# A change to a kernel

A Trainium2 kernel in raw Bass. Each change is traced through the code before it is run; then its result is given, and at the end why.

## The inputs

From the reference program:

~~~python
kernel_name = 'mk_recurrent_d1_jaxref_r4_5c5fb3'
~~~

The reference program's inputs, by name, type and shape:

~~~text
L0_attn_x: float32 [32, 512, 256]
L0_attn_x_proj_w: float32 [64, 256]
L0_attn_dt_proj_w: float32 [256, 32]
L0_attn_dt_proj_b: float32 [256]
L0_attn_A_log: float32 [256, 16]
L0_attn_D: float32 [256]
L0_attn_x_proj_b_w: float32 [64, 256]
L0_attn_dt_proj_b_w: float32 [256, 32]
L0_attn_dt_proj_b_b: float32 [256]
L0_attn_A_b_log: float32 [256, 16]
L0_attn_D_b: float32 [256]
L0_ffn_Wp1: float32 [256, 128]
L0_ffn_bp1: float32 [128]
L0_ffn_Wp2: float32 [128, 8]
L0_ffn_bp2: float32 [8]
L0_ffn_W1: float32 [8, 256, 512]
L0_ffn_b1: float32 [8, 512]
L0_ffn_W2: float32 [8, 512, 256]
L0_ffn_b2: float32 [8, 256]
L0_ffn_Wo: float32 [256, 256]
L0_ffn_bo: float32 [256]
~~~

## The kernel

This version passes the check below. Parts that the changes do not touch are left out, as marked.

~~~python
import concourse.bass as bass
from concourse import mybir
from contextlib import ExitStack
def mamba_moe_block(nc, x, xw_f, dtw_f, dtb_f, alog_f, d_f, xw_b, dtw_b, dtb_b, alog_b, d_b,
                    wp1, bp1, wp2, bp2, w1, b1, w2, b2, wo, bo,
                    w2o_dram, bias_dram, out):
    f32, bf16, u32 = mybir.dt.float32, mybir.dt.bfloat16, mybir.dt.uint32
    f32r = mybir.dt.float32r
    ALU, ACT = mybir.AluOpType, mybir.ActivationFunctionType
    NB, T, D = x.shape
    P = 128
    DT = D // P
    C = T // P
    N = alog_f.shape[1]
    R = dtw_f.shape[1]
    NE, _, F = w1.shape
    FT = F // P
    STEPS = 2 * N
    UNITS = 13
    RING = 4
    AHEAD = 4
    LEAD = 3
    UNIT_BANK = (1, 0, 1, 0, 1, 0, 1, 0, 1, 0, 1, 1, 0)
    EPS = 1e-5
    LN_SLACK = 7e-8
    SQ_SCALE, SQ_SHIFT, SQ_REST = 3 ** -0.5, -(3 ** 0.5) / 4, 13 / 16
    ctx = ExitStack()
    with ctx:
        def sb(name, shape, dt=f32):
            return ctx.enter_context(nc.sbuf_tensor(name, shape, dt))
        def pb(name):
            return ctx.enter_context(nc.psum_tensor(name, [P, T], f32))
        def sem(name):
            return ctx.enter_context(nc.semaphore(name))
# ... lines 35 to 41 left out
        wx = sb("wx", [P, DT, P])
# ... lines 43 to 49 left out
        diag_d = sb("diag_d", [P, DT, P])
# ... lines 51 to 82 left out
        mv = sb("mv", [P, C, 2])
        lnv = sb("lnv", [P, C])
        rs = sb("rs", [P, C])
        nwt = sb("nwt", [P, 2, C])
        shift = sb("shift", [P, C])
        xn = sb("xn", [P, C, D])
        xnT = sb("xnT", [P, DT, T])
        high = sb("high", [P, T], f32r)
        low = sb("low", [P, T], f32r)
        dbc = sb("dbc", [P, 2, 2, T], f32r)
        ex = sb("ex", [P, 2, DT, T])
        poly = sb("poly", [P, 2, DT, T])
        lg = sb("lg", [P, 2, DT, T])
        delta = sb("delta", [P, 2, 2, DT, T])
        dx = sb("dx", [P, 2, 2, DT, T])
        w1_sb = sb("w1_sb", [P, DT, F])
        w2o_sb = sb("w2o_sb", [P, FT, D])
        b1_sb = sb("b1_sb", [P, FT])
        bias3 = sb("bias3", [3, D], bf16)
        hT = sb("hT", [P, FT, T])
        zz = sb("zz", [P, C, D])
        gate = sb("gate", [P, C, D])
# ... lines 105 to 111 left out
        og = sb("og", [P, C, D])
# ... lines 113 to 117 left out
        yps = [pb("y0"), pb("y1")]
        fps = [pb("front0"), pb("front1")]
# ... lines 120 to 129 left out
        s_pf, s_hid = sem("front_bank_full"), sem("hidden_copied")
        s_hi, s_lo = sem("high_done"), sem("low_done")
        s_abs, s_relu, s_ex, s_sq, s_lg = (sem(n) for n in ("abs_done", "relu_done", "ex_done", "square_done", "lg_done"))
        s_poly, s_min, s_delta, s_dx = (sem(n) for n in ("poly_done", "log1p_done", "delta_done", "dx_done"))
# ... lines 134 to 142 left out
        s_skip = sem("skip_done")
        s_yev, s_y = sem("y_copied"), sem("y_tokens")
        s_passed = sem("wait_passed")
        s_yg, s_out, s_store = sem("yg_done"), sem("out_done"), sem("stored")
        def wait(eng, s, value):
            if not isinstance(value, int) or value > 0:
                eng.wait_ge(s, value)
        def wait_alone(eng, s, value):
            if not isinstance(value, int) or value > 0:
                eng.wait_ge(s, value)
                eng.sem_inc(s_passed, 1)
        def rows(body):
            def run(eng):
                for par in range(2):
                    body(par, par, False)
                if NB > 4:
                    with eng.Fori(1, NB // 2 - 1) as i:
                        for par in range(2):
                            body(i * 2 + par, par, False)
                for par in range(2):
                    body(NB - 2 + par, par, par == 1)
            return run
        x_rows = x.rearrange("b (p c) d -> b p (c d)", c=C)
        out_rows = out.rearrange("b (p c) d -> b p (c d)", c=C)
        w1_v = w1.rearrange("e (k p) f -> e p k f", p=P)
        w2_v = w2.rearrange("e (k p) d -> e p k d", p=P)
        b1_v = b1.rearrange("e (k p) -> e p k", p=P)
        w2o_v = w2o_dram.rearrange("e (k p) d -> e p k d", p=P)
        def one(view, row):
            return view[row] if isinstance(row, int) else view[bass.ds(row, 1)].squeeze(0)
        block = ctx.enter_context(nc.Block())
        @block.sync
        def _(sp):
            sp.dma_start(wo_sb[:, :, :], wo.rearrange("(k p) n -> p k n", p=P)).then_inc(s_wo, 16)
            for e in range(2):
# ... lines 178 to 190 left out
            for g, (bias, al, dd) in enumerate(((dtb_f, alog_f, d_f), (dtb_b, alog_b, d_b))):
                sp.dma_start(dtb[:, g, :], bias.rearrange("(k p) -> p k", p=P), allow_slow_non_contiguous=True).then_inc(s_wload, 16)
                sp.dma_start(alog[:, g, :, :], al.rearrange("(k p) n -> p k n", p=P)).then_inc(s_wload, 16)
                sp.dma_start(dskip[:, g, :], dd.rearrange("(k p) -> p k", p=P), allow_slow_non_contiguous=True).then_inc(s_wload, 16)
# ... lines 195 to 198 left out
            def store_w2o(i, a):
                wait_alone(sp, s_w2oc, i * 4 + 2 * a + 2)
                sp.dma_start(one(w2o_v, i * 2 - 2 + a), w2o_st[a][:, :, :]).then_inc(s_w2st[a], 16)
# ... lines 202 to 216 left out
            def load_expert(row):
                wait_alone(sp, s_pf, row * UNITS)
                wait_alone(sp, s_gelu, row)
                sel = sp.value_load(expert_row[0:1, row:row + 1] if isinstance(row, int) else expert_row[0:1, bass.ds(row, 1)],
                                    min_val=0, max_val=NE - 1)
                sp.dma_start(w1_sb[:, :, :], one(w1_v, sel)).then_inc(s_w, 16)
                sp.dma_start(w2o_sb[:, :, :], one(w2o_v, sel)).then_inc(s_w, 16)
                sp.dma_start(b1_sb[:, :], one(b1_v, sel), allow_slow_non_contiguous=True).then_inc(s_w, 16)
                sp.dma_start(bias3[:, :], one(bias_dram, sel)).then_inc(s_w, 16)
            def load_x(row):
                wait_alone(sp, s_xn, row * C)
                sp.dma_start(xin[:, :, :].rearrange("p c d -> p (c d)"), one(x_rows, row)).then_inc(s_x, 16)
            def store(row):
                wait_alone(sp, s_out, row + 1)
                sp.dma_start(one(out_rows, row), og[:, :, :].rearrange("p c d -> p (c d)")).then_inc(s_store, 16)
            def load_residual(row):
                wait_alone(sp, s_out, row)
                sp.dma_start(xres[:, :, :].rearrange("p c d -> p (c d)"), one(x_rows, row)).then_inc(s_xr, 16)
            def move_bc(row, par):
                wait_alone(sp, s_bps, (row - 1) * STEPS)
                wait_alone(sp, s_cps, (row - 1) * STEPS)
                wait_alone(sp, s_lo, row + 1)
                for g in range(2):
                    for a, part in enumerate((high, low)):
                        sp.dma_start(dbc[64 * a:64 * a + 64, par, g, :].bitcast(f32),
                                     part[64 * g:64 * g + 64, :].bitcast(f32)).then_inc(s_dbc, 16)
            load_expert(0)
            move_bc(0, 0)
            def body(row, par, last):
                if not last:
                    load_x(row + 1)
                    load_expert(row + 1)
                if isinstance(row, int) and row == 0:
                    load_residual(row)
                else:
                    store(row - 1)
                    load_residual(row)
                if not last:
                    move_bc(row + 1, 1 - par)
# ... lines 256 to 259 left out
        def _(pool):
            nc.gpsimd.memset(ident[:, :], 0.0).then_inc(s_ident0, 1)
            nc.gpsimd.memset(ones_row[:, :], 1.0).then_inc(s_const, 1)
            nc.gpsimd.memset(eps[:, :], EPS).then_inc(s_const, 1)
            nc.gpsimd.memset(sq_shift[:, :], SQ_SHIFT).then_inc(s_const, 1)
            nc.gpsimd.memset(ones3[:, :], 1.0).then_inc(s_const, 1)
            nc.gpsimd.memset(dtw_raw[:, :, :, :], 0.0).then_inc(s_dtz, 1)
            pool.wait_ge(s_ident0, 1)
            nc.gpsimd.affine_select(out=ident[:, :], in_=ident[:, :], compare_op=ALU.not_equal, fill=1.0, base=0,
                                    pattern=[[-1, P]], channel_multiplier=1).then_inc(s_ident, 1)
            def step_x(row, par, g):
                pool.wait_ge(s_delta, row * 2 + g + 1)
                pool.wait_ge(s_xnT, row * 2 + 2)
                wait(pool, s_bx, (row - 1) * STEPS)
                nc.gpsimd.tensor_tensor(dx[:, par, g, :, :], delta[:, par, g, :, :], xnT[:, :, :], ALU.mult).then_inc(s_dx, 1)
            def polynomial(row, g):
                pool.wait_ge(s_quad, row * 2 + g + 1)
                nc.gpsimd.tensor_tensor(poly[:, g, :, :], poly[:, g, :, :], ex[:, g, :, :], ALU.mult).then_inc(s_poly, 1)
            def times_b(row, par, s):
                g = s // N
                pool.wait_ge(s_bsb, row * STEPS + s + 1)
                if s % N == 0:
                    pool.wait_ge(s_dx, row * 2 + g + 1)
                wait(pool, s_scan, row * 2 * STEPS + 2 * (s - RING) + 2)
                nc.gpsimd.tensor_tensor(bx[:, s % RING, :, :], dx[:, par, g, :, :],
                                        b_sb[:, s % RING, :].unsqueeze(1).broadcast_to([P, DT, T]),
                                        ALU.mult).then_inc(s_bx, 1)
            def residual(row):
                pool.wait_ge(s_yg, row * 2 + 2)
                pool.wait_ge(s_xr, row * 16 + 16)
                nc.gpsimd.tensor_tensor(og[:, :, :], og[:, :, :], xres[:, :, :], ALU.add).then_inc(s_out, 1)
            for g in range(2):
                polynomial(0, g)
            for g in range(2):
                step_x(0, 0, g)
            def body(row, par, last):
                for s in range(STEPS):
                    times_b(row, par, s)
                    if not last and s in (22, 24):
                        polynomial(row + 1, (s - 22) // 2)
                    if not last and s in (26, 29):
                        step_x(row + 1, 1 - par, (s - 26) // 3)
                    if s == 9 and not (isinstance(row, int) and row == 0):
                        residual(row - 1)
            rows(body)(pool)
            residual(NB - 1)
        @block.scalar
        def _(act):
            A = nc.scalar.activation
            exp_ln = "natural_log_exp_and_others"
            act.preload_act_table_set(exp_ln)
            def normalise_scale(row):
                act.wait_ge(s_mv, row * C + C)
                wait(act, s_shift, row)
                A(lnv[:, :], mv[:, :, 1], ACT.Ln, bias=eps[:, :]).then_inc(s_ln, 1)
                act.wait_ge(s_ln, row + 1)
                A(rs[:, :], lnv[:, :], ACT.Exp, scale=-0.5).then_inc(s_rs, 1)
            def normalise(row):
                act.wait_ge(s_shift, row + 1)
                wait(act, s_zz, row * 2)
                for c in range(C):
                    A(xn[:, c, :], xin[:, c, :], ACT.Identity, scale=rs[:, c:c + 1], bias=shift[:, c:c + 1]).then_inc(s_xn, 1)
            def copy_xnT(row, k):
                act.wait_ge(s_pf, row * UNITS + k + 1)
                if k == 0:
                    wait(act, s_skip, row * DT)
                    wait(act, s_dx, row * 2)
                A(xnT[:, k, :].rearrange("p (q c) -> p c q", c=C), fps[UNIT_BANK[k]][:, :].rearrange("p (c q) -> p c q", c=C),
                  ACT.Copy).then_inc(s_xnT, 1)
            def high_part(row):
                act.wait_ge(s_pf, row * UNITS + 3)
                wait(act, s_dbc, row * 64)
                A(high[:, :], fps[UNIT_BANK[2]][:, :], ACT.Copy).then_inc(s_hi, 1)
            def absolute(row, par, q):
                g, k = q // DT, q % DT
                act.wait_ge(s_pf, row * UNITS + 5 + q)
                wait(act, s_poly, (row - 1) * 2 + g + 1)
                bank = fps[UNIT_BANK[4 + q]]
                A(ex[:, g, k, :], bank[:, :], ACT.Abs, bias=dtb[:, g, k:k + 1]).then_inc(s_abs, 1)
                wait(act, s_dx, (row - 1) * 2)
                wait(act, s_decay, (row - 1) * 2 * STEPS)
                A(delta[:, par, g, k, :], bank[:, :], ACT.Relu, bias=dtb[:, g, k:k + 1]).then_inc(s_relu, 1)
            def exp_abs(row, g):
                act.wait_ge(s_abs, row * 4 + 2 * g + 2)
                A(ex[:, g, :, :], ex[:, g, :, :], ACT.Exp, scale=-1.0).then_inc(s_ex, 1)
            def log_one_plus(row, g):
                act.wait_ge(s_ex, row * 2 + g + 1)
                wait(act, s_delta, (row - 1) * 2 + g + 1)
                A(lg[:, g, :, :], ex[:, g, :, :], ACT.Ln, bias=1.0).then_inc(s_lg, 1)
            def square(row, g):
                act.wait_ge(s_ex, row * 2 + g + 1)
                wait(act, s_min, (row - 1) * 2 + g + 1)
                A(poly[:, g, :, :], ex[:, g, :, :], ACT.Square, scale=SQ_SCALE, bias=sq_shift[:, :]).then_inc(s_sq, 1)
            def hidden(row, j):
                u = 3 if j == 0 else 7 + j
                act.wait_ge(s_pf, row * UNITS + u + 1)
                if j == 0:
                    act.wait_ge(s_w, row * 64 + 64)
                A(hT[:, j, :], fps[UNIT_BANK[u]][:, :], ACT.Identity, bias=b1_sb[:, j:j + 1]).then_inc(s_hid, 1)
            def gelu(row):
                act.wait_ge(s_hid, row * FT + FT)
                A(hT[:, :, :], hT[:, :, :], ACT.Gelu).then_inc(s_gelu, 1)
            def silu(row):
                act.wait_ge(s_zz, row * 2 + 2)
                wait(act, s_yg, row * 2)
                A(gate[:, :, :], zz[:, :, :], ACT.Silu).then_inc(s_gate, 1)
            def front(row, par, s):
                if s == 1:
                    normalise_scale(row)
                if s == 4:
                    normalise(row)
                if s in (7, 8):
                    copy_xnT(row, s - 7)
                if s == 11:
                    high_part(row)
                if s in (15, 16, 17, 18):
                    absolute(row, par, s - 15)
                if s in (17, 19):
                    exp_abs(row, (s - 17) // 2)
                if s in (18, 20):
                    square(row, (s - 18) // 2)
                if s in (19, 21):
                    log_one_plus(row, (s - 19) // 2)
                if s in (13, 20, 22, 24):
                    hidden(row, max(0, (s - 18) // 2))
                if s == 25:
                    gelu(row)
            act.wait_ge(s_const, 4)
            act.wait_ge(s_rv, 2)
            A(xl_ln[:, :], xl_mv[:, 1:2], ACT.Ln, bias=eps[0:NB, :]).then_inc(s_ra, 1)
            act.wait_ge(s_ra, 1)
            A(xl_rs[:, :], xl_ln[:, :], ACT.Exp, scale=-0.5).then_inc(s_ra, 1)
            act.wait_ge(s_rv, 3)
            A(xnl[:, :], xl[:, :], ACT.Identity, scale=xl_rs[:, :], bias=xl_shift[:, :]).then_inc(s_ra, 1)
            for s in range(5):
                front(0, 0, s)
# ... lines 396 to 405 left out
            act.wait_ge(s_rp, 2)
            A(hA[:, :], router_ps[:, 256:256 + NB], ACT.Gelu, bias=bp1_sb[:, :]).then_inc(s_ra, 1)
            act.preload_act_table_set(exp_ln)
            act.wait_ge(s_wload, 13 * 16)
# ... lines 410 to 413 left out
            act.wait_ge(s_rv, 6)
            A(lexp[:, :], router_ps[0:NB, 384:384 + NE], ACT.Exp, bias=lneg[:, :], accum_out=lsum[:, :]).then_inc(s_ra, 1)
            def copy_b(row, s):
                act.wait_ge(s_bps, row * STEPS + s + 1)
                wait(act, s_bx, row * STEPS + s - RING + 1)
                A(b_sb[:, s % RING, :], bps[s % 2][:, :], ACT.Copy).then_inc(s_bsb, 1)
            def copy_y(row):
                act.wait_ge(s_red, row * STEPS + STEPS)
                wait(act, s_y, row * 2)
                for k in range(2):
                    A(ysb[:, k, :], yps[k][:, :], ACT.Copy).then_inc(s_yev, 1)
            for s in range(9, STEPS):
                front(0, 0, s)
            act.preload_act_table_set(exp_ln)
            def make_decay(row, par, s):
                g, n = s // N, s % N
                for k in range(DT):
                    if n == 0:
                        act.wait_ge(s_delta, row * 2 + g + 1)
                    wait(act, s_scan, row * 2 * STEPS + 2 * (s - RING) + k + 1)
                    A(decay[:, s % RING, k, :], delta[:, par, g, k, :], ACT.Exp, scale=rate[:, g, k, n:n + 1]).then_inc(s_decay, 1)
            act.wait_ge(s_rate, 1)
            for s in range(LEAD):
# ... lines 437 to 439 left out
            def body(row, par, last):
                for s in range(STEPS):
                    if s + LEAD < STEPS:
                        make_decay(row, par, s + LEAD)
                    elif not last:
                        make_decay(row + 1, 1 - par, s + LEAD - STEPS)
                    if s == 1 and not (isinstance(row, int) and row == 0):
                        copy_y(row - 1)
                    if s + AHEAD - 1 < STEPS:
                        copy_b(row, s + AHEAD - 1)
                    elif not last:
                        copy_b(row + 1, s + AHEAD - 1 - STEPS)
                    if not last:
                        front(row + 1, 1 - par, s)
                    if s == 25:
                        silu(row)
                        act.preload_act_table_set(exp_ln)
            rows(body)(act)
            copy_y(NB - 1)
        @block.vector
        def _(dve):
            V = nc.vector
# ... lines 462 to 467 left out
            dve.wait_ge(s_ra, 2)
            V.scalar_tensor_tensor(xl_nwt[:, 0:1], xl_mv[:, 1:2], EPS, xl_rs[:, :], ALU.add, ALU.mult).then_inc(s_xnwt, 1)
            dve.wait_ge(s_xnwt, 1)
            V.scalar_tensor_tensor(xl_nwt[:, 1:2], xl_nwt[:, 0:1], -0.5, xl_rs[:, :], ALU.mult, ALU.mult).then_inc(s_xnwt, 1)
            dve.wait_ge(s_xnwt, 2)
            V.scalar_tensor_tensor(xl_rs[:, :], xl_nwt[:, 1:2], 1.5, xl_rs[:, :], ALU.add, ALU.mult).then_inc(s_xnwt, 1)
            dve.wait_ge(s_xnwt, 3)
            V.scalar_tensor_tensor(xl_shift[:, :], xl_mv[:, 0:1], -1.0, xl_rs[:, :], ALU.mult, ALU.mult).then_inc(s_rv, 1)
            def mean_variance(row):
                dve.wait_ge(s_x, row * 16 + 16)
                wait(dve, s_shift, row)
                for c in range(C):
                    V.bn_stats(stats[:, c, :], xin[:, c, :]).then_inc(s_bn, 1)
                wait_alone(dve, s_bn, row * C + C)
                for c in range(C):
                    V.bn_aggr(mv[:, c, :], stats[:, c, :]).then_inc(s_mv, 1)
            def shift_of(row):
                dve.wait_ge(s_rs, row + 1)
                wait(dve, s_xn, row * C)
                V.scalar_tensor_tensor(nwt[:, 0, :], mv[:, :, 1], EPS, rs[:, :], ALU.add, ALU.mult).then_inc(s_nwt, 1)
                dve.wait_ge(s_nwt, row * 3 + 1)
                V.scalar_tensor_tensor(nwt[:, 1, :], nwt[:, 0, :], -0.5, rs[:, :], ALU.mult, ALU.mult).then_inc(s_nwt, 1)
                dve.wait_ge(s_nwt, row * 3 + 2)
                V.scalar_tensor_tensor(rs[:, :], nwt[:, 1, :], 1.5, rs[:, :], ALU.add, ALU.mult).then_inc(s_nwt, 1)
                dve.wait_ge(s_nwt, row * 3 + 3)
                V.scalar_tensor_tensor(shift[:, :], mv[:, :, 0], -1.0, rs[:, :], ALU.mult, ALU.mult).then_inc(s_shift, 1)
            def low_part(row):
                dve.wait_ge(s_hi, row + 1)
                V.tensor_tensor(low[:, :], fps[UNIT_BANK[2]][:, :], high[:, :], ALU.subtract).then_inc(s_lo, 1)
            def quadratic(row, g):
                dve.wait_ge(s_sq, row * 2 + g + 1)
                V.tensor_scalar(poly[:, g, :, :], poly[:, g, :, :], SQ_REST, None, ALU.add).then_inc(s_quad, 1)
            def log1p(row, g):
                dve.wait_ge(s_lg, row * 2 + g + 1)
                dve.wait_ge(s_poly, row * 2 + g + 1)
                V.scalar_tensor_tensor(lg[:, g, :, :], lg[:, g, :, :], LN_SLACK, poly[:, g, :, :],
                                       ALU.add, ALU.min).then_inc(s_min, 1)
            def step_size(row, par, g):
                dve.wait_ge(s_min, row * 2 + g + 1)
                dve.wait_ge(s_relu, row * 4 + 2 * g + 2)
                V.tensor_tensor(delta[:, par, g, :, :], lg[:, g, :, :], delta[:, par, g, :, :], ALU.add).then_inc(s_delta, 1)
            def gate_input(row, v):
                dve.wait_ge(s_pf, row * UNITS + 12 + v)
                if v == 0:
                    wait(dve, s_gate, row)
                V.scalar_tensor_tensor(zz[:, 2 * v:2 * v + 2, :], fps[UNIT_BANK[11 + v]][:, :].rearrange("p (c d) -> p c d", c=2), 0.3,
                                       xn[:, 2 * v:2 * v + 2, :], ALU.mult, ALU.add).then_inc(s_zz, 1)
            def front(row, par, s):
                if s == 0:
                    mean_variance(row)
                if s == 2:
                    shift_of(row)
                if s == 11:
                    low_part(row)
                if s in (19, 21):
                    quadratic(row, (s - 19) // 2)
                if s in (22, 24):
                    log1p(row, (s - 22) // 2)
                if s in (23, 25):
                    step_size(row, par, (s - 23) // 2)
                if s == 31:
                    gate_input(row, 0)
            def output(row, par, v):
                dve.wait_ge(s_y, row * 2 + v + 1)
                dve.wait_ge(s_gate, row + 1)
                wait(dve, s_store, row * 16)
                V.tensor_tensor(og[:, 2 * v:2 * v + 2, :], fps[1 - v][:, :].rearrange("p (c d) -> p c d", c=2), gate[:, 2 * v:2 * v + 2, :], ALU.mult).then_inc(s_yg, 1)
            def times_c(row, s):
                dve.wait_ge(s_scan, row * 2 * STEPS + 2 * s + 2)
                dve.wait_ge(s_cps, row * STEPS + s + 1)
                wait(dve, s_red, row * STEPS + s - RING + 1)
                V.tensor_tensor(hc[:, s % RING, :, :], hs[:, s % 2, :, :],
                                cps[s % 2][:, :].unsqueeze(1).broadcast_to([P, DT, T]), ALU.mult).then_inc(s_hc, 1)
            def scan(row, s, k):
                g = s // N
                u = slice(None) if g == 0 else slice(None, None, -1)
                dve.wait_ge(s_bx, row * STEPS + s + 1)
                dve.wait_ge(s_decay, row * 2 * STEPS + 2 * s + k + 1)
                wait(dve, s_hc, row * STEPS + s - 1)
                V.tensor_tensor_scan(hs[:, s % 2, k, u], decay[:, s % RING, k, u], bx[:, s % RING, k, u], 0.0,
                                     ALU.mult, ALU.add).then_inc(s_scan, 1)
            for s in range(4):
                front(0, 0, s)
# ... lines 551 to 557 left out
            dve.wait_ge(s_wT, 1)
            V.tensor_copy(wx[:, :, :], wx_ps[:, 0:2 * P].rearrange("p (k m) -> p k m", k=DT)).then_inc(s_wev, 1)
            dtw_sum = dtw_ps[:, :].rearrange("r (g k m) -> r g k m", g=2, k=DT)
            V.tensor_copy(dtw_high[:, :, :, :], dtw_sum).then_inc(s_wev, 1)
# ... lines 562 to 565 left out
            for k in range(DT):
                V.tensor_scalar(diag_d[:, k, :], ident[:, :], dsum[:, k:k + 1], None, ALU.mult).then_inc(s_wev, 1)
            dve.wait_ge(s_rp, 3)
            V.max(lmax[:, :], router_ps[0:NB, 384:384 + NE]).then_inc(s_rv, 1)
            dve.wait_ge(s_rv, 5)
            V.tensor_scalar(lneg[:, :], lmax[:, 0:1], -1.0, None, ALU.mult).then_inc(s_rv, 1)
            dve.wait_ge(s_ra, 5)
            V.reciprocal(lrec[:, :], lsum[:, :]).then_inc(s_rv, 1)
            dve.wait_ge(s_rv, 7)
            V.tensor_scalar(probs[:, :], lexp[:, :], lrec[:, 0:1], None, ALU.mult).then_inc(s_rv, 1)
            dve.wait_ge(s_rv, 8)
            V.max(pmax[:, :], probs[:, :]).then_inc(s_rv, 1)
            dve.wait_ge(s_rv, 9)
            V.max_index(pidx[:, :], pmax[:, :], probs[:, :]).then_inc(s_rv, 1)
            dve.wait_ge(s_aexp, 1)
            V.tensor_scalar(rate[:, :, :, :].rearrange("p a k n -> p (a k n)"), rate[:, :, :, :].rearrange("p a k n -> p (a k n)"),
                            -1.0, None, ALU.mult).then_inc(s_rate, 1)
            dve.wait_ge(s_bias, 1)
            bias_sum = bias_ps[0:NE, 0:D]
# ... lines 585 to 595 left out
            def body(row, par, last):
                for s in range(STEPS):
                    scan(row, s, 0)
                    if s:
                        times_c(row, s - 1)
                    scan(row, s, 1)
                    if s == 3:
                        gate_input(row, 1)
                    if s in (4, 5) and not (isinstance(row, int) and row == 0):
                        output(row - 1, 1 - par, s - 4)
                    if not last:
                        front(row + 1, 1 - par, s)
                times_c(row, STEPS - 1)
            rows(body)(dve)
            for v in range(2):
                output(NB - 1, 1, v)
        @block.tensor
        def _(pe):
            M = nc.tensor.matmul
            pe.wait_ge(s_ident, 1)
            pe.wait_ge(s_wo, 16)
            with pe.Fori(1, NE // 2 + 1) as i:
                for a in range(2):
                    pe.wait_ge(s_w2[a], i * 16)
                    for h in range(2):
                        for j in range(2):
                            for k in range(DT):
                                ins = nc.tensor.transpose(w2T_ps[h][:, (j * DT + k) * P:(j * DT + k + 1) * P],
                                                          w2_in[a][:, 2 * h + j, k * P:(k + 1) * P], ident[:, :])
                        ins.then_inc(s_w2T, 1)
                    for h in range(2):
                        pe.wait_ge(s_w2Tc, i * 4 + (2 * a + h - 3))
                        pe.wait_ge(s_w2oc, i * 4 + (2 * a + h - 3))
                        for j in range(2):
                            for k in range(DT):
                                ins = M(w2o_ps[a][h][:, j * D:(j + 1) * D], w2T[:, 2 * h + j, k, :], wo_sb[:, k, :],
                                        start=(k == 0), stop=(k == DT - 1))
                        ins.then_inc(s_w2o, 1)
            def unit(row, u):
                if u < 2:
                    wait(pe, s_yg, (row - 1) * 2 - 1 + u)
                elif u < 4:
                    pe.wait_ge(s_xnT, row * 2 + u - 1)
                elif u == 4:
                    pe.wait_ge(s_lo, row + 1)
                elif u == 5:
                    pe.wait_ge(s_hid, row * FT + 1)
                elif u < 10:
                    pe.wait_ge(s_relu, row * 4 + u - 5)
                else:
                    pe.wait_ge(s_hid, row * FT + (2, 4, 3)[u - 10])
                return fps[UNIT_BANK[u]]
            def transpose_xn(row, k):
                bank = unit(row, k)
                pe.wait_ge(s_xn, row * C + C)
                for c in range(C):
                    ins = nc.tensor.transpose(bank[:, c * P:(c + 1) * P], xn[:, c, k * P:(k + 1) * P], ident[:, :])
                ins.then_inc(s_pf, 1)
            def project(row, k):
                if k == 0:
                    unit(row, 2)
                    pe.wait_ge(s_xnT, row * 2 + 2)
                ins = M(fps[UNIT_BANK[2]][:, :], wx[:, k, :], xnT[:, k, :], start=(k == 0), stop=(k == DT - 1))
                if k == DT - 1:
                    ins.then_inc(s_pf, 1)
            def expand_delta(row, par, q):
                g, k = q // DT, q % DT
                bank = unit(row, 4 + q)
                if q == 0:
                    pe.wait_ge(s_dbc, row * 64 + 64)
                M(bank[:, :], dtw_high[:, g, k, :], dbc[:, par, g, :], start=True, stop=False)
                M(bank[:, :], dtw_low[:, g, k, :], dbc[:, par, g, :], start=False, stop=True).then_inc(s_pf, 1)
            def ffn_in(row, j, k):
                u = 3 if j == 0 else 7 + j
                if k == 0:
                    unit(row, u)
                    pe.wait_ge(s_w, row * 64 + 64)
                ins = M(fps[UNIT_BANK[u]][:, :], w1_sb[:, k, j * P:(j + 1) * P], xnT[:, k, :], start=(k == 0), stop=(k == DT - 1))
                if k == DT - 1:
                    ins.then_inc(s_pf, 1)
            def ffn_out(row, part):
                v, h, half = part // 4, part // 2 % 2, part % 2
                c, to = 2 * v + h, fps[UNIT_BANK[11 + v]][:, h * D:(h + 1) * D]
                if part % 4 == 0:
                    unit(row, 11 + v)
                    pe.wait_ge(s_gelu, row + 1)
                for j in range(half * 2, half * 2 + 2):
                    M(to, hT[:, j, :].rearrange("p (q c) -> p c q", c=C)[:, c, :], w2o_sb[:, j, :], start=(j == 0), stop=False)
                if half:
                    ins = M(to, ones3[:, :], bias3[:, :], start=False, stop=True)
                    if h:
                        ins.then_inc(s_pf, 1)
            def front(row, par, s):
                if s in (5, 6):
                    transpose_xn(row, s - 5)
                if s in (8, 9):
                    project(row, s - 8)
                if s in (10, 11):
                    ffn_in(row, 0, s - 10)
                if 13 <= s < 17:
                    expand_delta(row, par, s - 13)
                if 17 <= s < 23:
                    ffn_in(row, (s - 15) // 2, (s - 15) % 2)
                if s >= 27:
                    ffn_out(row, s - 27)
            def broadcast_b(row, par, s):
                wait(pe, s_bsb, row * STEPS + s - 1)
                g, n = s // N, s % N
                M(bps[s % 2][:, :], selector[:, n:n + 1].broadcast_to([P, P]), dbc[:, par, g, :], start=True, stop=True).then_inc(s_bps, 1)
            def broadcast_c(row, par, s):
                wait(pe, s_hc, row * STEPS + s - 1)
                g, n = s // N, s % N
                M(cps[s % 2][:, :], selector[:, N + n:N + n + 1].broadcast_to([P, P]), dbc[:, par, g, :], start=True, stop=True).then_inc(s_cps, 1)
            def skip_term(row, k):
                M(yps[k][:, :], diag_d[:, k, :], xnT[:, k, :], start=False, stop=False).then_inc(s_skip, 1)
            def add_state(row, s):
                if s == 0:
                    wait(pe, s_yev, row * 2)
                pe.wait_ge(s_hc, row * STEPS + s + 1)
                for k in range(DT):
                    ins = M(yps[k][:, :], ident[:, :], hc[:, s % RING, k, :], start=(s == 0), stop=(s == STEPS - 1))
                ins.then_inc(s_red, 1)
            def tokens_of_y(row, v, last_front):
                pe.wait_ge(s_zz, last_front * 2 + 1 + v)
                pe.wait_ge(s_yev, row * 2 + 2)
                for h in range(2):
                    for k in range(DT):
                        to = fps[1 - v][:, h * D + k * P:h * D + (k + 1) * P]
                        ins = nc.tensor.transpose(to, ysb[:, k, :].rearrange("p (q c) -> p c q", c=C)[:, 2 * v + h, :], ident[:, :])
                ins.then_inc(s_y, 1)
            pe.wait_ge(s_ra, 3)
            pe.wait_ge(s_w2oc, 2 * NE + 4)
            for k in range(DT):
                ins = nc.tensor.transpose(router_ps[:, k * NB:(k + 1) * NB], xnl[:, k * P:(k + 1) * P], ident[0:NB, 0:NB])
            ins.then_inc(s_rp, 1)
            pe.wait_ge(s_wload, 13 * 16)
            for k in range(DT):
                nc.tensor.transpose(wx_ps[:, k * P:(k + 1) * P], xw_raw[:, k * P:(k + 1) * P], ident[:, :])
            for g in range(2):
                for k in range(DT):
                    ins = nc.tensor.transpose(dtw_ps[:, (2 * g + k) * P:(2 * g + k + 1) * P], dtw_raw[:, g, k, :], ident[:, :])
            ins.then_inc(s_wT, 1)
            pe.wait_ge(s_rload, 5 * 16)
            pe.wait_ge(s_rv, 4)
            for k in range(DT):
                ins = M(router_ps[:, 256:256 + NB], wp1_sb[:, k, :], xlT[:, k, :], start=(k == 0), stop=(k == DT - 1))
            ins.then_inc(s_rp, 1)
            for s in (5, 6):
                front(0, 0, s)
            pe.wait_ge(s_b2T, 32)
            for k in range(DT):
                M(bias_ps[0:NE, 0:D], b2T[:, k, :], wo_sb[:, k, :], start=(k == 0), stop=False)
            M(bias_ps[0:NE, 0:D], ones_row[:, 0:NE], bo_row[:, :], start=False, stop=True).then_inc(s_bias, 1)
            pe.wait_ge(s_ra, 4)
            M(router_ps[0:NB, 384:384 + NE], hA[:, :], wp2_sb[:, :], start=True, stop=False)
            M(router_ps[0:NB, 384:384 + NE], ones_row[:, 0:NB], bp2_row[:, :], start=False, stop=True).then_inc(s_rp, 1)
            pe.wait_ge(s_sel, 1)
            pe.wait_ge(s_wev, 6)
# ... lines 754 to 759 left out
            def body(row, par, last):
                for s in range(STEPS):
                    if s + 1 < STEPS:
                        broadcast_c(row, par, s + 1)
                    elif not last:
                        broadcast_c(row + 1, 1 - par, 0)
                    if s + AHEAD < STEPS:
                        broadcast_b(row, par, s + AHEAD)
                    elif not last:
                        broadcast_b(row + 1, 1 - par, s + AHEAD - STEPS)
                    if s < 3:
                        ffn_out(row, 5 + s)
                    if s in (2, 3) and not (isinstance(row, int) and row == 0):
                        tokens_of_y(row - 1, s - 2, row)
                    if not last:
                        front(row + 1, 1 - par, s)
                    add_state(row, s)
                    if s < DT:
                        skip_term(row, s)
            rows(body)(pe)
            for v in range(2):
                tokens_of_y(NB - 1, v, NB - 1)
_INS = ["L0_attn_x", "L0_attn_x_proj_w", "L0_attn_dt_proj_w", "L0_attn_dt_proj_b", "L0_attn_A_log", "L0_attn_D",
        "L0_attn_x_proj_b_w", "L0_attn_dt_proj_b_w", "L0_attn_dt_proj_b_b", "L0_attn_A_b_log", "L0_attn_D_b",
        "L0_ffn_Wp1", "L0_ffn_bp1", "L0_ffn_Wp2", "L0_ffn_bp2", "L0_ffn_W1", "L0_ffn_b1", "L0_ffn_W2", "L0_ffn_b2",
        "L0_ffn_Wo", "L0_ffn_bo"]
def kernel(**inputs):
# ... lines 787 to 791 left out
    for name in _INS:
        a = _np.ascontiguousarray(inputs[name])
        arrays[f"in_{name}_dram"] = a
        args.append(nc.dram_tensor(f"in_{name}_dram", a.shape, mybir.dt.from_np(a.dtype), kind="ExternalInput").ap())
    ne, f, d = inputs["L0_ffn_W2"].shape
    w2o = nc.dram_tensor("w2o_scratch", (ne, f, d), mybir.dt.float32, kind="Internal").ap()
    bias = nc.dram_tensor("bias_scratch", (ne, 3, d), mybir.dt.bfloat16, kind="Internal").ap()
    out = nc.dram_tensor("out_0_dram", inputs["L0_attn_x"].shape, mybir.dt.float32, kind="ExternalOutput").ap()
# ... lines 800 to 803 left out
~~~

## The check

Each version is built for the chip and then run in the instruction-level simulator with its race detector on. The run must end, and the outputs must be finite and agree with the reference within bounds. A version can fail by a data race, a semaphore race, a deadlock, NaN or inf, wrong values, a read of memory that it has not written, or a refusal by the build. The simulator fills memory that was never written with NaN and refuses most reads of bytes that still belong to an earlier tile. The race detector takes semaphore waits and drains, with what follows from them, as order. Queue order serves between TensorE's matmuls and transposes, except in the row-tile case below; on another engine it does not order a compute instruction's write after an earlier compute instruction's read, whatever the distance. It also counts as data races, when nothing orders them, two engines on one PSUM bank and 32-partition quadrant, reads included; two matmuls from different row tiles of one tiling mode into one bank and quadrant; and two Pool instructions in which different Q7 cores both read or both write the same 16 partitions, the cores being counted from each operand's start partition. A wait on an engine's compute instruction covers its earlier compute instructions. Most reads of SBUF or PSUM bytes last written under another tensor's name are refused, padding included.

## Change 1, to the kernel above

~~~diff
--- before.py
+++ after.py
@@ -20,7 +20,7 @@
     RING = 4
     AHEAD = 4
     LEAD = 3
-    UNIT_BANK = (1, 0, 1, 0, 1, 0, 1, 0, 1, 0, 1, 1, 0)
+    UNIT_BANK = (0, 1, 0, 1, 0, 1, 0, 1, 0, 0, 1, 0, 1)
     EPS = 1e-5
     LN_SLACK = 7e-8
     SQ_SCALE, SQ_SHIFT, SQ_REST = 3 ** -0.5, -(3 ** 0.5) / 4, 13 / 16
@@ -168,6 +168,8 @@
         w2_v = w2.rearrange("e (k p) d -> e p k d", p=P)
         b1_v = b1.rearrange("e (k p) -> e p k", p=P)
         w2o_v = w2o_dram.rearrange("e (k p) d -> e p k d", p=P)
+        def expand_unit(q):
+            return 3 + q if q < DT else 7 + q
         def one(view, row):
             return view[row] if isinstance(row, int) else view[bass.ds(row, 1)].squeeze(0)
         block = ctx.enter_context(nc.Block())
@@ -288,17 +290,19 @@
                 pool.wait_ge(s_yg, row * 2 + 2)
                 pool.wait_ge(s_xr, row * 16 + 16)
                 nc.gpsimd.tensor_tensor(og[:, :, :], og[:, :, :], xres[:, :, :], ALU.add).then_inc(s_out, 1)
-            for g in range(2):
-                polynomial(0, g)
-            for g in range(2):
-                step_x(0, 0, g)
+            polynomial(0, 0)
+            step_x(0, 0, 0)
             def body(row, par, last):
                 for s in range(STEPS):
                     times_b(row, par, s)
-                    if not last and s in (22, 24):
-                        polynomial(row + 1, (s - 22) // 2)
-                    if not last and s in (26, 29):
-                        step_x(row + 1, 1 - par, (s - 26) // 3)
+                    if not last and s == 22:
+                        polynomial(row + 1, 0)
+                    if not last and s == 26:
+                        step_x(row + 1, 1 - par, 0)
+                    if s == 6:
+                        polynomial(row, 1)
+                    if s == 12:
+                        step_x(row, par, 1)
                     if s == 9 and not (isinstance(row, int) and row == 0):
                         residual(row - 1)
             rows(body)(pool)
@@ -332,9 +336,10 @@
                 A(high[:, :], fps[UNIT_BANK[2]][:, :], ACT.Copy).then_inc(s_hi, 1)
             def absolute(row, par, q):
                 g, k = q // DT, q % DT
-                act.wait_ge(s_pf, row * UNITS + 5 + q)
+                u = expand_unit(q)
+                act.wait_ge(s_pf, row * UNITS + u + 1)
                 wait(act, s_poly, (row - 1) * 2 + g + 1)
-                bank = fps[UNIT_BANK[4 + q]]
+                bank = fps[UNIT_BANK[u]]
                 A(ex[:, g, k, :], bank[:, :], ACT.Abs, bias=dtb[:, g, k:k + 1]).then_inc(s_abs, 1)
                 wait(act, s_dx, (row - 1) * 2)
                 wait(act, s_decay, (row - 1) * 2 * STEPS)
@@ -351,11 +356,10 @@
                 wait(act, s_min, (row - 1) * 2 + g + 1)
                 A(poly[:, g, :, :], ex[:, g, :, :], ACT.Square, scale=SQ_SCALE, bias=sq_shift[:, :]).then_inc(s_sq, 1)
             def hidden(row, j):
-                u = 3 if j == 0 else 7 + j
-                act.wait_ge(s_pf, row * UNITS + u + 1)
+                act.wait_ge(s_pf, row * UNITS + 6 + j)
                 if j == 0:
                     act.wait_ge(s_w, row * 64 + 64)
-                A(hT[:, j, :], fps[UNIT_BANK[u]][:, :], ACT.Identity, bias=b1_sb[:, j:j + 1]).then_inc(s_hid, 1)
+                A(hT[:, j, :], fps[UNIT_BANK[5 + j]][:, :], ACT.Identity, bias=b1_sb[:, j:j + 1]).then_inc(s_hid, 1)
             def gelu(row):
                 act.wait_ge(s_hid, row * FT + FT)
                 A(hT[:, :, :], hT[:, :, :], ACT.Gelu).then_inc(s_gelu, 1)
@@ -372,18 +376,27 @@
                     copy_xnT(row, s - 7)
                 if s == 11:
                     high_part(row)
-                if s in (15, 16, 17, 18):
+                if s in (15, 16):
                     absolute(row, par, s - 15)
-                if s in (17, 19):
-                    exp_abs(row, (s - 17) // 2)
-                if s in (18, 20):
-                    square(row, (s - 18) // 2)
-                if s in (19, 21):
-                    log_one_plus(row, (s - 19) // 2)
-                if s in (13, 20, 22, 24):
-                    hidden(row, max(0, (s - 18) // 2))
+                if s == 17:
+                    exp_abs(row, 0)
+                if s == 18:
+                    square(row, 0)
+                if s == 19:
+                    log_one_plus(row, 0)
+                if s in (18, 20, 22, 24):
+                    hidden(row, (s - 18) // 2)
                 if s == 25:
                     gelu(row)
+                if s in (27, 28):
+                    absolute(row, par, s - 25)
+            def late_front(row, s):
+                if s == 0:
+                    exp_abs(row, 1)
+                if s == 2:
+                    square(row, 1)
+                if s == 3:
+                    log_one_plus(row, 1)
             act.wait_ge(s_const, 4)
             act.wait_ge(s_rv, 2)
             A(xl_ln[:, :], xl_mv[:, 1:2], ACT.Ln, bias=eps[0:NB, :]).then_inc(s_ra, 1)
@@ -449,6 +462,7 @@
                         copy_b(row, s + AHEAD - 1)
                     elif not last:
                         copy_b(row + 1, s + AHEAD - 1 - STEPS)
+                    late_front(row, s)
                     if not last:
                         front(row + 1, 1 - par, s)
                     if s == 25:
@@ -519,19 +533,19 @@
                     shift_of(row)
                 if s == 11:
                     low_part(row)
-                if s in (19, 21):
-                    quadratic(row, (s - 19) // 2)
-                if s in (22, 24):
-                    log1p(row, (s - 22) // 2)
-                if s in (23, 25):
-                    step_size(row, par, (s - 23) // 2)
+                if s == 19:
+                    quadratic(row, 0)
+                if s == 22:
+                    log1p(row, 0)
+                if s == 23:
+                    step_size(row, par, 0)
                 if s == 31:
                     gate_input(row, 0)
             def output(row, par, v):
                 dve.wait_ge(s_y, row * 2 + v + 1)
                 dve.wait_ge(s_gate, row + 1)
                 wait(dve, s_store, row * 16)
-                V.tensor_tensor(og[:, 2 * v:2 * v + 2, :], fps[1 - v][:, :].rearrange("p (c d) -> p c d", c=2), gate[:, 2 * v:2 * v + 2, :], ALU.mult).then_inc(s_yg, 1)
+                V.tensor_tensor(og[:, 2 * v:2 * v + 2, :], fps[v][:, :].rearrange("p (c d) -> p c d", c=2), gate[:, 2 * v:2 * v + 2, :], ALU.mult).then_inc(s_yg, 1)
             def times_c(row, s):
                 dve.wait_ge(s_scan, row * 2 * STEPS + 2 * s + 2)
                 dve.wait_ge(s_cps, row * STEPS + s + 1)
@@ -601,6 +615,11 @@
                     scan(row, s, 1)
                     if s == 3:
                         gate_input(row, 1)
+                        quadratic(row, 1)
+                    if s == 7:
+                        log1p(row, 1)
+                    if s == 9:
+                        step_size(row, par, 1)
                     if s in (4, 5) and not (isinstance(row, int) and row == 0):
                         output(row - 1, 1 - par, s - 4)
                     if not last:
@@ -638,12 +657,12 @@
                     pe.wait_ge(s_xnT, row * 2 + u - 1)
                 elif u == 4:
                     pe.wait_ge(s_lo, row + 1)
-                elif u == 5:
-                    pe.wait_ge(s_hid, row * FT + 1)
-                elif u < 10:
-                    pe.wait_ge(s_relu, row * 4 + u - 5)
+                elif u < 7:
+                    pe.wait_ge(s_relu, row * 4 + u - 4)
+                elif u < 11:
+                    pe.wait_ge(s_hid, row * FT + (1, 2, 4, 3)[u - 7])
                 else:
-                    pe.wait_ge(s_hid, row * FT + (2, 4, 3)[u - 10])
+                    pe.wait_ge(s_relu, row * 4 + u - 8)
                 return fps[UNIT_BANK[u]]
             def transpose_xn(row, k):
                 bank = unit(row, k)
@@ -660,17 +679,16 @@
                     ins.then_inc(s_pf, 1)
             def expand_delta(row, par, q):
                 g, k = q // DT, q % DT
-                bank = unit(row, 4 + q)
+                bank = unit(row, expand_unit(q))
                 if q == 0:
                     pe.wait_ge(s_dbc, row * 64 + 64)
                 M(bank[:, :], dtw_high[:, g, k, :], dbc[:, par, g, :], start=True, stop=False)
                 M(bank[:, :], dtw_low[:, g, k, :], dbc[:, par, g, :], start=False, stop=True).then_inc(s_pf, 1)
             def ffn_in(row, j, k):
-                u = 3 if j == 0 else 7 + j
                 if k == 0:
-                    unit(row, u)
+                    unit(row, 5 + j)
                     pe.wait_ge(s_w, row * 64 + 64)
-                ins = M(fps[UNIT_BANK[u]][:, :], w1_sb[:, k, j * P:(j + 1) * P], xnT[:, k, :], start=(k == 0), stop=(k == DT - 1))
+                ins = M(fps[UNIT_BANK[5 + j]][:, :], w1_sb[:, k, j * P:(j + 1) * P], xnT[:, k, :], start=(k == 0), stop=(k == DT - 1))
                 if k == DT - 1:
                     ins.then_inc(s_pf, 1)
             def ffn_out(row, part):
@@ -690,12 +708,12 @@
                     transpose_xn(row, s - 5)
                 if s in (8, 9):
                     project(row, s - 8)
-                if s in (10, 11):
-                    ffn_in(row, 0, s - 10)
-                if 13 <= s < 17:
+                if s in (13, 14):
                     expand_delta(row, par, s - 13)
-                if 17 <= s < 23:
+                if 15 <= s < 23:
                     ffn_in(row, (s - 15) // 2, (s - 15) % 2)
+                if s in (24, 25):
+                    expand_delta(row, par, s - 22)
                 if s >= 27:
                     ffn_out(row, s - 27)
             def broadcast_b(row, par, s):
@@ -720,7 +738,7 @@
                 pe.wait_ge(s_yev, row * 2 + 2)
                 for h in range(2):
                     for k in range(DT):
-                        to = fps[1 - v][:, h * D + k * P:h * D + (k + 1) * P]
+                        to = fps[v][:, h * D + k * P:h * D + (k + 1) * P]
                         ins = nc.tensor.transpose(to, ysb[:, k, :].rearrange("p (q c) -> p c q", c=C)[:, 2 * v + h, :], ident[:, :])
                 ins.then_inc(s_y, 1)
             pe.wait_ge(s_ra, 3)
~~~

### Trace

1. The hunks in order, without judgement.
   - `UNIT_BANK`: the front-bank table is changed for 13 units over `fps[0]`, `fps[1]`.
   - `expand_unit`: q 0, 1, 2, 3 give units 3, 4, 9, 10.
   - Pool: the prologue keeps only g=0. `polynomial(row, 1)` moves to s=6 and `step_x(row, par, 1)` to s=12 of the row's own body (`poly`, `ex`, `dx`, `xnT`; `s_poly`, `s_dx`).
   - ACT `absolute` and `hidden`: new unit numbers and `s_pf` counts.
   - ACT `front`: the g=1 `absolute` goes to s=27, 28. `late_front` does exp, square and log of g=1 at s=0, 2, 3 of the next body.
   - DVE: `front` keeps g=0; quadratic, log1p and step_size of g=1 go to s=3, 7, 9. `output` reads `fps[v]`.
   - PE: `unit` waits, `expand_delta`, `ffn_in`, the `front` schedule, and `tokens_of_y` into `fps[v]`.

2. Bank table. Units 0 to 12 lie in banks 0,1,0,1,0,1,0,1,0,0,1,0,1. Does each unit wait for the last reader of its bank?
   - u2 (bank 0) follows u0 and waits `s_xnT` row*2+1. u3 (bank 1) follows u1 and waits row*2+2.
   - u4 follows u2 and waits `s_lo`, and `low_part` itself waits `s_hi`, so both readers are covered.
   - u5 follows u3 with `s_relu` +1; u6 follows u4 with +2.
   - u7 follows u5 with `s_hid` +1; u8 follows u6 with +2.
   - u9 (bank 0) follows u8 with +4; u10 (bank 1) follows u7 with +3.
   - u11 follows u9 with `s_relu` row*4+3; u12 follows u10 with +4.

   Every predecessor matches. The Trainium skill's page on PSUM makes any two engines on one bank and quadrant a collision, reads included; these waits keep the readers and PE apart.

3. Tokens. `tokens_of_y` writes `fps[v]` after `s_zz >= last_front*2+1+v`, and `gate_input(row, v)` reads unit 11+v, which is bank v. Unit 0 of row r waits `s_yg >= 2r-3`, which is `output(r-2, 0)` on bank 0. Unit 1 waits 2r-2, which is `output(r-2, 1)` on bank 1. For r=1 the value is negative and skipped, but `transpose_xn` waits `s_xn`, and `normalise(1)` waits `s_zz >= 2`. Both banks are covered.

4. `s_pf` counts. PE issue order is u0, u1 (s=5, 6), u2 (8, 9), u3, u4 (13, 14), u5 to u8 (15 to 22), u9, u10 (24, 25), u11 (27 to 30), u12 (31 and the next body's 0 to 2). `absolute` waits u+1, `hidden` waits 6+j, `gate_input` waits 12+v. The numbers agree.

5. The g=1 chain in body row. exp at ACT 0 waits `s_abs >= row*4+4`, met by the previous body's s=28. Square at ACT 2 leads to quadratic at DVE 3, polynomial at Pool 6, log1p at DVE 7 (also after `s_lg` from ACT 3), and step_size at DVE 9. Then `make_decay(row, ..., 16)` at ACT 13 waits `s_delta >= row*2+2`, and `times_b` at s=16 waits `s_dx >= row*2+2`, after Pool's s=12. With N = 16 (as s=31 in `front` and `ffn_out` parts 0 to 7 imply), these consumers come after their producers in step numbers.

6. Reuse of `ex[:, 1]`. Is `absolute(row+1, q=2)` at ACT 27 ordered after the ACT read in `log_one_plus(row, 1)`? `make_decay` at ACT 13 waits `s_delta`, which follows `s_min`, which follows `s_lg`. The Pool reader is covered by `wait(act, s_poly, (row - 1) * 2 + g + 1)`. Both orders hold.

7. Reuse of `xnT`, because `step_x(row, par, 1)` now reads `xnT` of row inside body row. Who overwrites it? ACT in body row calls `front(row + 1, 1 - par, s)`, and at s=7 that is `copy_xnT(row + 1, 0)`. The diff leaves its guard as it was: `wait(act, s_dx, row * 2)`, with row here being row+1. So there is no data race, but ACT at s=7 waits for both `step_x` of the current row.

8. Can that wait be met? Take body row 0, which is unrolled with row an int. ACT at s=7 needs `s_dx >= 1*2 = 2`.
   - The prologue's `step_x(0, 0, 0)` gives 1. The second increment is `step_x(0, 0, 1)`, under `if s == 12:` in Pool's body.
   - Pool runs in order: `times_b(0, 0, s)` comes first in each step, so steps 0 to 12 of `times_b` must pass before that call.
   - `times_b` at s=11 has `pool.wait_ge(s_bsb, row * STEPS + s + 1)`, which is 12; at s=12 it is 13.
   - `s_bsb` is incremented only by `copy_b` on ACT. The body's step s does `copy_b(row, s + AHEAD - 1)`, that is s+3. When ACT reaches the front of s=7 it has issued `copy_b` up to index 10, giving `s_bsb` = 11.
   - Index 11 belongs to ACT step 8, behind the blocked `copy_xnT`; index 12 belongs to ACT step 9.

   ACT at s=7 therefore waits for Pool's s=12, and Pool stops at s=11 waiting for ACT's s=8.

9. Could something else release it? The prologue lines for `copy_b` are left out. The body calls `copy_b` from index 3 upward, so the prologue owes indices 0 to 2. The count 11 follows from that, and the scheme of one count per step in `times_b` and `copy_b` leaves no room for a surplus. No other printed line increments `s_dx`. The Trainium skill's PSUM page says the ScalarE, VectorE and GpSimdE queues are strict FIFO, so neither a later `copy_b` nor a later `step_x` can overtake the blocked instruction. In the version before the change, both `step_x(0, 0, g)` stood before the loop, so the same wait was met at once.

10. The remaining engines only follow. DVE reaches step_size at s=9, since decay up to index 10 and `bx` up to 10 exist, then starves at scan 11 for `bx`. PE's step 7 and later front calls wait on `s_xnT`, which no longer comes. SP waits on `s_xn`, `s_pf` and `s_out`.

11. Weighing. Banks, unit counts, semaphore orders and buffer reuse all agree. The single fault is the cycle between ACT at s=7 (`s_dx >= 2`) and Pool at s=11 (`s_bsb >= 12`). It is met in the first body on every schedule, before any output is stored, and needs no unlucky timing. The forecast is that the run stops without ending.

Verdict before the run: it deadlocks (chance of passing: 3 in 100).

### Result

The version deadlocked.

~~~text
DeadlockException: Deadlock detected!
simulate(): machine quiescent with 8 timeline(s) still parked — deadlock:
  Core 0: PL waits for ACT, ACT waits for PL.
  The program has branches, so an instruction said to be still to come may never run.
  Core 0: PL is stuck at I-513 (EventSemaphore, just before kernel.py:286): b_sbuf (Sem159) is 11 and must be >= 12. ACT I-1639 (Activation, kernel.py:432) would add 1, but comes 4 instructions after I-1632, where ACT is stuck; 180 more instructions would add to it.
  Core 0: ACT is stuck at I-1632 (Activation, kernel.py:331): dx_done (Sem136) is 1 and must be >= 2. PL I-520 (TensorTensor, kernel.py:276) would add 1, but comes 5 instructions after I-513, where PL is stuck; 10 more instructions would add to it.
  Core 0: SP is stuck at I-207 (EventSemaphore, just before kernel.py:243): low_done (Sem127) is 1 and must be >= 2. DVE I-4092 (TensorTensor, kernel.py:510) would add 1, but comes 6 instructions after I-4081, where DVE is stuck; 4 more instructions would add to it.
  Core 0: DVE is stuck at I-4081 (EventSemaphore, just before kernel.py:561): bx_done (Sem160) is 11 and must be >= 12. PL I-514 (TensorTensor, kernel.py:286) would add 1, but comes 1 instruction after I-513, where PL is stuck; 180 more instructions would add to it.
  Core 0: PE is stuck at I-7235 (EventSemaphore, just before kernel.py:677): xnT_done (Sem123) is 2 and must be >= 3. ACT I-1632 (Activation, kernel.py:331) would add 1, but ACT is stuck at it; 9 more instructions wo
~~~

## Trying a fix

Steps 7 and 8 found this fault. ACT waits at kernel.py:331 in `copy_xnT` with `dx_done` 1, needing 2; PL waits before line 286 in `times_b` with `b_sbuf` 11, needing 12. The second `dx_done` must come before Pool's s=11, yet after DVE's s=9.

~~~diff
--- before.py
+++ after.py
@@ -302,5 +302,5 @@
                     if s == 6:
                         polynomial(row, 1)
-                    if s == 12:
+                    if s == 10:
                         step_x(row, par, 1)
                     if s == 9 and not (isinstance(row, int) and row == 0):
~~~

`times_b` at s=10 needs `s_bsb` 11, which ACT gives before its s=7 front. `step_x` then needs DVE's s=9 `step_size`; decay and `bx` up to index 9 exist, and PE issues `broadcast_c` for index 9 before its s=8 `project` blocks. So `dx_done` reaches 2 and the `xnT` guard stays whole. Later rows repeat the same counts. The remaining risk is a fault beyond s=11 that the deadlock hid, or a setup use of the swapped banks in left-out lines. Chance of passing: 88 in 100.

The patched version passed the check.

The run confirms that with `step_x(row, par, 1)` at s=10 every wait is met and no race is reported; the patched version was not run on a chip. The patch cures the cycle and adds no wait. ACT's s=7 copy still waits for DVE's s=9 and Pool's s=10. Moving the `xnT` copies and their dependants later might mend it too; that was not tried.

## Why change 1 failed

The rule is in the code's own waits: an in-order engine must not wait for work that another in-order engine reaches only after a later step of the first. The Trainium skill's PSUM page calls the ScalarE and GpSimdE queues strict FIFO.

Before the change, both `step_x` calls for row 0 ran before the loop, and those for later rows at s=26 and 29 of the previous body.

A chip would hang too (not run), since no timing breaks the cycle.

The trace in hindsight. The forecast was right. Step 8 decided it, and the message confirms both of its counts.

Step 10 errs twice. "SP waits on `s_xn`, `s_pf` and `s_out`" is false: SP is stuck in `move_bc` on `s_lo`, 1 against 2. "PE's step 7 and later front calls wait on `s_xnT`" is off too: PE's `front` does nothing at s=7, and the first such wait is `project` at s=8, where 3 is needed and 2 is there.

Step 3's "For r=1 the value is negative" holds for unit 0 (-1), but unit 1's value is 0; both are skipped.

Step 9 inferred the unseen prologue's three `copy_b` calls, and the printed 11 agrees with that. Step 5's N = 16 was also inferred.

The pass of the patched version bears out step 11's "single fault" as far as the check reaches: the deadlock hid no second failure.

To carry over. When work is moved later in a software-pipelined loop, recheck every wait on its semaphore on other engines: an overwrite guard placed earlier in the same body can deadlock if the moved work depends on a later step of the waiting engine.
